# A change to a kernel

A Trainium2 kernel in raw Bass. Each change is traced through the code before it is run; then its result is given, and at the end why.

## The inputs

From the reference program:

~~~python
kernel_name = 'mk_perceiver_d1_seqx_r2_b5b8dc'
~~~

The reference program's inputs, by name, type and shape:

~~~text
x: float32 [2, 128, 2048]
ctx_4096: float32 [2, 2048, 2048]
L0_xattn_x1_scale: float32 [1]
L0_xattn_x1_zp: float32 [1]
L0_xattn_x2_scale: float32 [1]
L0_xattn_x2_zp: float32 [1]
L0_attn_Wq: float32 [2048, 2048]
L0_attn_Wkv: float32 [2048, 128]
L0_attn_Wo: float32 [2048, 2048]
L0_ffn_qweight: int32 [256, 2048]
L0_ffn_qzeros: int32 [16, 256]
L0_ffn_scales: float32 [16, 2048]
L0_ffn_bias: float32 [2048]
~~~

## The kernel

This version passes the check below. Parts that the changes do not touch are left out, as marked.

~~~python
import numpy as np
import concourse.bass as bass
from concourse import mybir
from contextlib import ExitStack
F32 = mybir.dt.float32
F32R = mybir.dt.float32r
BF16 = mybir.dt.bfloat16
U8 = mybir.dt.uint8
U16 = mybir.dt.uint16
I32 = mybir.dt.int32
ALU = mybir.AluOpType
ACT = mybir.ActivationFunctionType
AXX = mybir.AxisListType.X
P = 128
B = 2
D = 2048
KT = D // P
CH = 512
NCH = D // CH
HEADS = 32
DH = D // HEADS
GRP = 4
PAIRS = KT // GRP
UNITS = B * GRP
EPS = 1e-5
QSHIFT = 128.0
MASKED = -3.0e38
RING = 4
Q8 = 8
BITS = 4
GROUPSIZE = 128
QROWS = D * BITS // 32
HALVES = QROWS // P
PACK = 32 // BITS
PER_GROUP = GROUPSIZE // PACK
CTX_TILES = B * KT
GROUPS = D // GROUPSIZE
NPAIR = KT // 2
CBLK = 32
W_Q, W_O, W_F, W_END = 0, 16, 32, 48
USED = list(range(W_O + 3)) + [W_O + 4, W_O + 3] + list(range(W_O + 5, W_END))
def slot_of(w):
    return w % RING if w < W_O else (w - W_O) % (RING + 1)
def before_in_slot(w):
    if w < W_O + RING:
        return w - RING
    return W_O - 1 if w == W_O + RING else w - RING - 1
def slopes():
    start = 2.0 ** (-2.0 ** (-(np.log2(HEADS) - 3)))
    return [float(np.float32(start ** (i + 1))) for i in range(HEADS)]
def perceiver(nc, x, ctx_in, s1, z1, s2, z2, wq, wkv, wo, qweight, qzeros, scales, bias, out):
    ctx_tiles = ctx_in.rearrange("b (t p) n -> (b t) p n", p=P)
    wq_rows = wq.rearrange("(p t) n -> p t n", t=KT)
    wkv_rows = wkv.rearrange("(p t) n -> p t n", t=KT)
    wo_rows = wo.rearrange("(t p) n -> p t n", p=P)
    with ExitStack() as ec:
        def sb(name, shape, dt):
            return ec.enter_context(nc.sbuf_tensor(name, shape, dt))
        def sem(name):
            return ec.enter_context(nc.semaphore(name))
        resid = sb("resid", [P, B, D], F32)
        work = sb("work", [P, B, D], F32)
        with nc.sbuf_tensor("nib_pad", [P, D], F32), nc.sbuf_tensor("nib_a", [P, D], F32) as nib_a:
            pass
        xt_hi = sb("xt_hi", [P, KT, B * P], F32R)
        with nc.sbuf_tensor("raw_fifth", [P, D], F32) as raw_fifth, nc.sbuf_tensor("corr_r", [P, D], F32R) as corr_r:
            pass
        xt_lo = sb("xt_lo", [P, KT, B * P], F32R)
        w_hi = sb("w_hi", [P, RING, D], F32R)
        with nc.sbuf_tensor("raw", [P, RING, D], F32) as raw:
            pass
        w_lo = sb("w_lo", [P, RING, D], F32R)
        with nc.sbuf_tensor("scale", [P, HALVES, D], F32) as scale:
            pass
        alibi = sb("alibi", [P, GRP, 2 * PAIRS, P], F32)
        with nc.sbuf_tensor("a16", [P, B, D], BF16) as a16, nc.sbuf_tensor("a8", [P, B, D], U8) as a8:
            pass
        with nc.sbuf_tensor("kv_pad", [P, D], F32), nc.sbuf_tensor("kv_raw", [P, D], F32) as kv_raw:
            pass
        hd_hi = sb("hd_hi", [P, KT, B * P], F32R)
        with nc.sbuf_tensor("at", [P, KT, B * P], BF16) as at, nc.sbuf_tensor("q16", [P, 2, D], BF16) as q16:
            pass
        hd_lo = sb("hd_lo", [P, KT, B * P], F32R)
        with nc.sbuf_tensor("q8", [P, Q8, D], U8) as q8:
            pass
        with nc.sbuf_tensor("packed", [P, HALVES, D], I32) as packed:
            pass
        qt_hi = sb("qt_hi", [P, B, PAIRS, P], F32R)
        qt_lo = sb("qt_lo", [P, B, PAIRS, P], F32R)
        prob_t = sb("prob_t", [P, 2, 2 * CH], F32)
        with nc.sbuf_tensor("sel", [P, NCH, P], F32) as sel:
            pass
        with nc.sbuf_tensor("scale_hi", [P, HALVES, D], BF16) as scale_hi:
            pass
        k_split = sb("k_split", [P, 2, B, 2, P], F32R)
        sb("scale_end", [P, D // 2], F32)
        kv_t = sb("kv_t", [P, B * P], F32)
        k_t = sb("k_t", [P, B * P], F32)
        v_rows = sb("v_rows", [P, B, DH], F32)
        ident = sb("ident", [P, P], F32)
        ident16 = sb("ident16", [P, P], BF16)
        ones16 = sb("ones16", [P, P], BF16)
        group_of = sb("group_of", [P, HALVES, P], F32R)
        rsum = sb("rsum", [P, B * P], F32R)
        prm_row = sb("prm_row", [1, 4], F32)
        one_cols = sb("one_cols", [1, P], F32)
        prm = sb("prm", [P, 4], F32)
        inv = sb("inv", [P, 4], F32)
        dif = sb("dif", [P, 4], F32)
        ss = sb("ss", [P, 1], F32)
        kdd = sb("kdd", [P, 1], F32)
        rowsum = sb("rowsum", [P, B], F32)
        rowterm = sb("rowterm", [P, B], F32)
        warm = sb("warm", [P, 1], F32)
        eps_col = sb("eps_col", [P, 1], F32)
        stats = sb("stats", [P, B, NCH, 6], F32)
        mv = sb("mv", [P, B, 2], F32)
        var4 = sb("var4", [P, B], F32)
        sd2 = sb("sd2", [P, B], F32)
        nt = sb("nt", [P, 2], F32)
        rstd = sb("rstd", [P, B], F32)
        neg_mx = sb("neg_mx", [P, 2, 8], F32)
        den = sb("den", [P, 2, 8], F32)
        rden = sb("rden", [P, 2, 8], F32)
        part_lo = sb("part_lo", [P, 2], F32)
        one_row = sb("one_row", [P, 1], F32)
        q_rows_at = [work[:, 0, 0:CH], work[:, 0, CH:2 * CH]]
        colsum_at = work[:, 0, 2 * CH:3 * CH]
        prob_slots = [work[:, 1, 0:D // 2], work[:, 1, D // 2:D], work[:, 0, D // 2:D]]
        corr = work[:, 0]
        corr_z = work[:, 1]
        nib_slots = [nib_a[:], work[:, 0], work[:, 1]]
        zraw = kv_t[:].bitcast(I32)
        rsum_t = k_t[:]
        rtmp = kv_t[:]
        kv_hi_t = hd_hi[:].rearrange("p k m -> p (k m)")[:, 0:D]
        kv_lo_t = hd_hi[:].rearrange("p k m -> p (k m)")[:, D:2 * D]
        alibi_flat = alibi[:].rearrange("p g h k -> p g (h k)")
        hi_slots = [w_hi[:, s] for s in range(RING)] + [xt_hi[:].rearrange("p k m -> p (k m)")[:, 0:D]]
        lo_slots = [w_lo[:, s] for s in range(RING)] + [xt_lo[:].rearrange("p k m -> p (k m)")[:, 0:D]]
        raw_slots = [raw[:, s] for s in range(RING)] + [raw_fifth[:]]
        bank = ec.enter_context(nc.psum_tensor("bank", [P, 8, CH], F32))
        x_loaded = [sem(f"x_loaded{b}") for b in range(B)]
        prm_loaded = sem("prm_loaded")
        prm_spread = sem("prm_spread")
        wkv_loaded = sem("wkv_loaded")
        ctx_loaded = [sem(f"ctx_loaded{s}") for s in range(RING)]
        w_loaded = [sem(f"w_loaded{s}") for s in range(RING + 1)]
        packed_loaded = sem("packed_loaded")
        scales_loaded = sem("scales_loaded")
        corr_loaded = sem("corr_loaded")
        bias_loaded = sem("bias_loaded")
        k_dup = sem("k_dup")
        k_zero = sem("k_zero")
        k_hi_set = sem("k_hi_set")
        k_lo_set = sem("k_lo_set")
        stored = sem("stored")
        idents_set = sem("idents_set")
        eps_set = sem("eps_set")
        pool_step = sem("pool_step")
        alibi_set = sem("alibi_set")
        dve_step = sem("dve_step")
        prm_set = sem("prm_set")
        var_set = sem("var_set")
        sd_set = sem("sd_set")
        a16_set = sem("a16_set")
        norm1 = sem("norm1")
        a8_set = sem("a8_set")
        at_done = sem("at_done")
        at_set = sem("at_set")
        ctx_q = sem("ctx_q")
        ctx_c = sem("ctx_c")
        ctx_mm = sem("ctx_mm")
        sel_zero = sem("sel_zero")
        sel_set = sem("sel_set")
        colsum_out = sem("colsum_out")
        ctx_done = sem("ctx_done")
        resid1 = sem("resid1")
        norm_set = sem("norm_set")
        tr_done = sem("tr_done")
        hi_out = sem("hi_out")
        lo_out = sem("lo_out")
        w_hi_set = sem("w_hi_set")
        w_lo_set = sem("w_lo_set")
        f_hi_set = sem("f_hi_set")
        f_lo_set = sem("f_lo_set")
        kv_hi_set = sem("kv_hi_set")
        kv_lo_set = sem("kv_lo_set")
        w_used = sem("w_used")
        q_done = sem("q_done")
        kv_done = sem("kv_done")
        kv_out = sem("kv_out")
        vt_done = sem("vt_done")
        v_out = sem("v_out")
        q_out = sem("q_out")
        qt_done = sem("qt_done")
        qt_hi_out = sem("qt_hi_out")
        qt_lo_out = sem("qt_lo_out")
        score_done = sem("score_done")
        score_out = sem("score_out")
        mx_set = sem("mx_set")
        exp_done = sem("exp_done")
        prob_set = sem("prob_set")
        pt_done = sem("pt_done")
        pt_out_act = sem("pt_out_act")
        pt_out_dve = sem("pt_out_dve")
        av_done = sem("av_done")
        masks_set = sem("masks_set")
        corr_zero = sem("corr_zero")
        corr_set = sem("corr_set")
        corr_hi = sem("corr_hi")
        corr_split = sem("corr_split")
        nib_set = sem("nib_set")
        scale_set = sem("scale_set")
        d8_set = sem("d8_set")
        rs_done = sem("rs_done")
        rs_set = sem("rs_set")
        rs_out = sem("rs_out")
        o_done = sem("o_done")
        resid2 = sem("resid2")
        ffn_done = sem("ffn_done")
        final_set = sem("final_set")
        block = ec.enter_context(nc.Block())
        COLSUM_BANK = (4, 3)
        AT_BANK = 6
        Q_BANK = (0, 4)
        QT_BANK, SCORE_BANK, PROB_BANK, HEADS_BANK = 1, 2, 5, 7
        O_BANK = ((0, 4), (1, 2), (0, 4), (6, 7))
        def tr_bank(n, g):
            if n == 0:
                return g % 3
            return 1 + g % 3 if n == 1 else 4 * (n % B) + g
        def nibble_values(m, e):
            return nib_slots[m % 3].bitcast(BF16).rearrange("p (n e) -> p n e", e=2)[:, :, e]
        def arrivals(w):
            return 16 * sum(slot_of(v) == slot_of(w) for v in range(w + 1))
        def slot_free(engine, w):
            if w >= RING:
                engine.wait_ge(w_used, USED.index(before_in_slot(w)) + 1)
        def attention_over(engine):
            engine.wait_ge(lo_out, 4 * B + UNITS)
        @block.sync
        def _(sp):
            for i, p in enumerate((s1, z1, s2, z2)):
                sp.dma_start(prm_row[0:1, i:i + 1], p.unsqueeze(0)).then_inc(prm_loaded, 16)
            sp.dma_start(resid[:, 0, :], x[0]).then_inc(x_loaded[0], 16)
            for s in range(RING):
                sp.dma_start(raw[:, s, :], ctx_tiles[s]).then_inc(ctx_loaded[s], 16)
            sp.dma_start(resid[:, 1, :], x[1]).then_inc(x_loaded[1], 16)
            for i in range(RING, CTX_TILES):
                if i == KT + 6:
                    sp.wait_ge(a16_set, 2)
                    sp.dma_start(kv_raw[:].rearrange("p (t n) -> p t n", t=KT), wkv_rows).then_inc(wkv_loaded, 16)
                sp.wait_ge(ctx_q, i - RING + 1)
                sp.dma_start(raw[:, i % RING, :], ctx_tiles[i]).then_inc(ctx_loaded[i % RING], 16)
            def load_granule(rows, base, w):
                slot_free(sp, w)
                n, kq = divmod(w - base, 4)
                sp.dma_start(raw_slots[slot_of(w)].rearrange("p (t n) -> p t n", t=4),
                             rows[:, 4 * kq:4 * kq + 4, n * CH:(n + 1) * CH]).then_inc(w_loaded[slot_of(w)], 16)
            for w in range(W_Q, W_O):
                if w < RING:
                    sp.wait_ge(ctx_q, CTX_TILES - RING + w + 1)
                load_granule(wq_rows, W_Q, w)
            for w in range(W_O, W_O + 8):
                load_granule(wo_rows, W_O, w)
            attention_over(sp)
            sp.wait_ge(corr_zero, 1)
            for blk in range(3):
                r = slice(CBLK * blk, CBLK * blk + GROUPS)
                sp.dma_start(zraw[r, :], qzeros).then_inc(corr_loaded, 16)
                sp.dma_start(corr[r, :], scales).then_inc(corr_loaded, 16)
            for w in range(W_O + 8, W_F):
                load_granule(wo_rows, W_O, w)
                if w - W_O in (8, 9):
                    h = w - W_O - 8
                    for i in range(GROUPS // HALVES):
                        g = h * (GROUPS // HALVES) + i
                        sp.dma_start(scale[i * PER_GROUP:(i + 1) * PER_GROUP, h, :],
                                     scales[g:g + 1, :].to_broadcast([PER_GROUP, D])).then_inc(scales_loaded, 16)
                if w - W_O in (10, 11):
                    h = w - W_O - 10
                    sp.dma_start(packed[:, h, :], qweight[h * P:(h + 1) * P, :]).then_inc(packed_loaded, 16)
                if w - W_O == 11:
                    sp.wait_ge(corr_set, 1)
                    for blk in range(2):
                        sp.dma_start(corr[CBLK * blk + GROUPS:CBLK * blk + GROUPS + 1, :],
                                     bias.unsqueeze(0)).then_inc(bias_loaded, 16)
            for b in range(B):
                for n in range(NCH):
                    c = slice(n * CH, (n + 1) * CH)
                    sp.wait_ge(final_set, NCH * b + n + 1)
                    sp.dma_start(out[b, :, c], resid[:, b, c]).then_inc(stored, 16)
            sp.wait_ge(stored, 16 * B * NCH)
        @block.gpsimd
        def _(pool):
            steps = [0]
            def link(ins):
                steps[0] += 1
                ins.then_inc(pool_step, 1)
                pool.wait_ge(pool_step, steps[0])
            nc.gpsimd.memset(one_cols[:], 1.0).then_inc(idents_set, 1)
            nc.gpsimd.memset(eps_col[:], EPS / 4).then_inc(eps_set, 1)
            link(nc.gpsimd.memset(ident16[:], 0.0))
            nc.gpsimd.affine_select(out=ident16[:], in_=ident16[:], compare_op=ALU.not_equal, fill=1.0, base=0,
                                    pattern=[[-1, P]], channel_multiplier=1).then_inc(idents_set, 1)
            nc.gpsimd.memset(ones16[:], 1.0).then_inc(idents_set, 1)
            link(nc.gpsimd.memset(ident[:], 0.0))
            nc.gpsimd.affine_select(out=ident[:], in_=ident[:], compare_op=ALU.not_equal, fill=1.0, base=0,
                                    pattern=[[-1, P]], channel_multiplier=1).then_inc(idents_set, 1)
            kq = kv_t[:, 0:P]
            link(nc.gpsimd.iota(kv_t[:, P:2 * P].bitcast(I32), pattern=[[1, P]], base=0, channel_multiplier=-1))
            link(nc.gpsimd.tensor_copy(kq, kv_t[:, P:2 * P].bitcast(I32)))
            link(nc.gpsimd.affine_select(out=kq, in_=kq, compare_op=ALU.is_ge, fill=MASKED, base=0,
                                         pattern=[[-1, P]], channel_multiplier=1))
            sl = slopes()
            for h in range(HEADS):
                g, r = divmod(h, 2 * PAIRS)
                last = nc.gpsimd.tensor_scalar(alibi[:, g, r, :], kq, sl[h], None, ALU.mult)
            last.then_inc(alibi_set, 1)
            pool.wait_ge(alibi_set, 1)
            wide = kv_t[:].rearrange("p (h c) -> p h c", h=HALVES)
            link(nc.gpsimd.memset(wide, 0.0))
            for h in range(HALVES):
                for blk in range(3):
                    c0 = CBLK * blk + h * (GROUPS // HALVES)
                    own = wide[:, h, c0:c0 + GROUPS // HALVES]
                    link(nc.gpsimd.memset(own, 1.0))
                    link(nc.gpsimd.affine_select(out=own, in_=own, compare_op=ALU.is_ge, fill=0.0, base=0,
                                                 pattern=[[-PER_GROUP, GROUPS // HALVES]], channel_multiplier=1))
                    link(nc.gpsimd.affine_select(out=own, in_=own, compare_op=ALU.is_ge, fill=0.0,
                                                 base=PER_GROUP - 1, pattern=[[PER_GROUP, GROUPS // HALVES]],
                                                 channel_multiplier=-1))
            nc.gpsimd.tensor_copy(group_of[:], wide).then_inc(masks_set, 1)
            link(nc.gpsimd.memset(part_lo[:], 0.0))
            link(nc.gpsimd.memset(part_lo[CBLK:2 * CBLK, 0:1], -1.0))
            link(nc.gpsimd.memset(part_lo[2 * CBLK:3 * CBLK, 1:2], -1.0))
            link(nc.gpsimd.memset(one_row[:], 0.0))
            for blk in range(2):
                pool.wait_ge(masks_set, 1 + blk)
                nc.gpsimd.affine_select(out=one_row[:], in_=one_row[:], compare_op=ALU.not_equal, fill=1.0,
                                        base=-(CBLK * blk + GROUPS), pattern=[[0, 1]],
                                        channel_multiplier=1).then_inc(masks_set, 1)
            pool.wait_ge(ctx_done, B * NCH)
            nc.gpsimd.memset(k_split[:].bitcast(F32), 0.0).then_inc(k_zero, 1)
            attention_over(pool)
            link(nc.gpsimd.memset(zraw.bitcast(F32), 0.0))
            nc.gpsimd.memset(corr, 0.0).then_inc(corr_zero, 1)
        @block.scalar
        def _(act):
            def sqrt_of(n):
                b = n % B
                act.wait_ge(var_set, n + 1)
                nc.scalar.activation(sd2[:, b:b + 1], mv[:, b, 1:2], ACT.Sqrt, bias=eps_col[:],
                                     scale=0.25).then_inc(sd_set, 1)
            def round_ctx(i):
                act.wait_ge(ctx_loaded[i % RING], 16 * (i // RING + 1))
                if i >= Q8:
                    act.wait_ge(ctx_c, i - Q8 + 1)
                nc.scalar.activation(q8[:, i % Q8], raw[:, i % RING, :], ACT.Identity, bias=prm[:, 3:4],
                                     scale=inv[:, 2:3]).then_inc(ctx_q, 1)
            def quantise_rows(b):
                act.wait_ge(norm1, b + 1)
                nc.scalar.activation(a8[:, b], work[:, b, :], ACT.Identity, bias=prm[:, 1:2],
                                     scale=inv[:, 0:1]).then_inc(a8_set, 1)
            def upper(n, g):
                b = n % B
                to = xt_hi if n < B else hd_hi
                act.wait_ge(tr_done, 4 * n + g + 1)
                nc.scalar.activation(to[:, 4 * g:4 * g + 4, b * P:(b + 1) * P],
                                     bank[:, tr_bank(n, g), :].rearrange("p (t m) -> p t m", t=4),
                                     ACT.Copy).then_inc(hi_out, 1)
            def upper_w(w):
                s = slot_of(w)
                act.wait_ge(w_loaded[s], arrivals(w))
                nc.scalar.activation(hi_slots[s], raw_slots[s], ACT.Copy).then_inc(w_hi_set, 1)
            def q_rows(u):
                n, b = divmod(u, B)
                if b == 0:
                    act.wait_ge(q_done, n + 1)
                else:
                    act.wait_ge(w_used, USED.index(W_Q + 4 * n + 3) + 1)
                if u >= 2:
                    act.wait_ge(qt_done, u - 1)
                nc.scalar.activation(q_rows_at[u % 2], bank[:, Q_BANK[u % B], :], ACT.Copy).then_inc(q_out, 1)
            def q_t_hi(u):
                act.wait_ge(qt_done, u + 1)
                if u >= 2:
                    act.wait_ge(score_done, u - 1)
                nc.scalar.activation(qt_hi[:, u % B], bank[:, QT_BANK, :].rearrange("p (t m) -> p t m", t=4),
                                     ACT.Copy).then_inc(qt_hi_out, 1)
            def exps(u):
                act.wait_ge(mx_set, u + 1)
                prob = prob_slots[u % 3]
                for h in range(2 * PAIRS):
                    c = slice(h * P, (h + 1) * P)
                    ins = nc.scalar.activation(prob[:, c], prob[:, c], ACT.Exp, scale=-1.0,
                                               bias=neg_mx[:, u % 2, h:h + 1], accum_out=den[:, u % 2, h:h + 1])
                ins.then_inc(exp_done, 1)
            def probs_t_out(u):
                act.wait_ge(pt_done, 2 * u + 1)
                if u >= 2:
                    act.wait_ge(av_done, u - 1)
                nc.scalar.activation(prob_t[:, u % 2, 0:CH], bank[:, PROB_BANK, :], ACT.Copy).then_inc(pt_out_act, 1)
            def heads_hi(u):
                g, b = divmod(u, B)
                act.wait_ge(av_done, u + 1)
                nc.scalar.activation(hd_hi[:, 4 * g:4 * g + 4, b * P:(b + 1) * P],
                                     bank[:, HEADS_BANK, :].rearrange("p (t m) -> p t m", t=4),
                                     ACT.Copy).then_inc(hi_out, 1)
# ... lines 411 to 482 left out
            def less_eight(m):
                act.wait_ge(nib_set, m + 1)
                values = nib_slots[m % 3]
                nc.scalar.activation(values.bitcast(BF16), values.bitcast(U16), ACT.Copy,
                                     bias=-8.0).then_inc(d8_set, 1)
            for w in range(W_O + 6, W_O + 14):
                upper_w(w)
            act.wait_ge(bias_loaded, 16 * 2)
            nc.scalar.activation(corr_r[:], corr, ACT.Copy).then_inc(corr_hi, 1)
            upper_w(W_O + 14)
            upper_w(W_O + 15)
            less_eight(0)
            sqrt_of(4)
# ... lines 496 to 502 left out
            nc.scalar.activation(rsum_t.bitcast(F32R), bank[:, 7, 0:B * P], ACT.Identity,
                                 bias=one_row[:]).then_inc(rs_set, 1)
            for m in range(2, NPAIR):
                less_eight(m)
        @block.vector
        def _(dve):
            steps = [0]
            def link(ins):
                steps[0] += 1
                ins.then_inc(dve_step, 1)
                dve.wait_ge(dve_step, steps[0])
            def moments(b, ins):
                link(ins)
                nc.vector.bn_aggr(mv[:, b, :], stats[:, b].rearrange("p c s -> p (c s)")).then_inc(var_set, 1)
            def stats_of(b, n):
                return nc.vector.bn_stats(stats[:, b, n, :], resid[:, b, n * CH:(n + 1) * CH])
            def reciprocal_sd(n):
                b = n % B
                dve.wait_ge(var_set, n + 1)
                nc.vector.tensor_scalar(var4[:, b:b + 1], mv[:, b, 1:2], 0.25, EPS / 4, ALU.mult, ALU.add)
                dve.wait_ge(sd_set, n + 1)
                link(nc.vector.reciprocal(nt[:, 0:1], sd2[:, b:b + 1]))
                link(nc.vector.scalar_tensor_tensor(out=nt[:, 1:2], in0=nt[:, 0:1], scalar=var4[:, b:b + 1],
                                                    in1=sd2[:, b:b + 1], op0=ALU.mult, op1=ALU.add))
                link(nc.vector.reciprocal(rstd[:, b:b + 1], nt[:, 1:2]))
            def normalise(b):
                return nc.vector.tensor_scalar(work[:, b, :], resid[:, b, :], mv[:, b, 0:1], rstd[:, b:b + 1],
                                               ALU.subtract, ALU.mult)
            def remainder(n, g):
                b = n % B
                hi, lo = (xt_hi, xt_lo) if n < B else (hd_hi, hd_lo)
                dve.wait_ge(hi_out, 4 * n + g + 1 + (0 if n < B else UNITS))
                nc.vector.tensor_tensor(lo[:, 4 * g:4 * g + 4, b * P:(b + 1) * P],
                                        bank[:, tr_bank(n, g), :].rearrange("p (t m) -> p t m", t=4),
                                        hi[:, 4 * g:4 * g + 4, b * P:(b + 1) * P].bitcast(F32),
                                        ALU.subtract).then_inc(lo_out, 1)
            def remainder_w(w):
                s = slot_of(w)
                dve.wait_ge(w_hi_set, w + 1)
                nc.vector.tensor_tensor(lo_slots[s], raw_slots[s], hi_slots[s].bitcast(F32),
                                        ALU.subtract).then_inc(w_lo_set, 1)
# ... lines 544 to 549 left out
            def selector():
                dve.wait_ge(prm_set, 1)
                nc.vector.memset(sel[:], 0.0).then_inc(sel_zero, 1)
                dve.wait_ge(sel_zero, 1)
                for n in range(NCH):
                    r = slice(P // NCH * n, P // NCH * n + 1)
                    ins = nc.vector.tensor_scalar(sel[r, n, :], sel[r, n, :], dif[r, 1:2], None, ALU.add)
                ins.then_inc(sel_set, 1)
            def first_moments(b):
                dve.wait_ge(x_loaded[b], 16)
                for n in range(NCH):
                    ins = stats_of(b, n)
                moments(b, ins)
            def normalise_first(b):
                reciprocal_sd(b)
                normalise(b).then_inc(norm1, 1)
            def shift_first(b):
                dve.wait_ge(a8_set, b + 1)
                nc.vector.tensor_scalar(a16[:, b, :], a8[:, b, :], -QSHIFT, None, ALU.add, ALU.add,
                                        accum_out=rowsum[:, b:b + 1]).then_inc(a16_set, 1)
                dve.wait_ge(a16_set, b + 1)
            def add_row_term(b):
                link(nc.vector.tensor_scalar(rowterm[:, b:b + 1], rowsum[:, b:b + 1], dif[:, 3:4], kdd[:],
                                             ALU.mult, ALU.add))
                link(nc.vector.tensor_scalar(rowterm[:, b:b + 1], rowterm[:, b:b + 1], ss[:], None, ALU.mult))
                link(nc.vector.tensor_scalar(resid[:, b, :], resid[:, b, :], rowterm[:, b:b + 1], None, ALU.add))
            def first_t_out(b):
                dve.wait_ge(at_done, b + 1)
                for h in range(2):
                    nc.vector.tensor_copy(at[:, 8 * h:8 * h + 8, b * P:(b + 1) * P],
                                          bank[:, AT_BANK + h, :].bitcast(BF16).rearrange("p (t m) -> p t m", t=8)
                                          ).then_inc(at_set, 1)
            def convert_ctx(i):
                dve.wait_ge(ctx_q, i + 1)
                if i >= 2:
                    dve.wait_ge(ctx_mm, i - 1)
                nc.vector.tensor_scalar(q16[:, i % 2], q8[:, i % Q8], -QSHIFT, None, ALU.add).then_inc(ctx_c, 1)
            def colsums(b):
                dve.wait_ge(ctx_mm, KT * (b + 1))
                if b == 1:
                    dve.wait_ge(tr_done, 4)
                nc.vector.tensor_copy(colsum_at, bank[:, COLSUM_BANK[b], :]).then_inc(colsum_out, 1)
            def first_residual(b, n):
                c = slice(n * CH, (n + 1) * CH)
                dve.wait_ge(ctx_done, NCH * b + n + 1)
                nc.vector.scalar_tensor_tensor(out=resid[:, b, c], in0=bank[:, 4 * b + n, :], scalar=ss[:],
                                               in1=resid[:, b, c], op0=ALU.mult, op1=ALU.add).then_inc(resid1, 1)
                dve.wait_ge(resid1, NCH * b + n + 1)
                return stats_of(b, n)
# ... lines 599 to 634 left out
                convert_ctx(KT + i)
            for g in range(4):
                remainder(0, g)
                if g < 3:
                    convert_ctx(KT + 8 + g)
            for i in range(11, 14):
                convert_ctx(KT + i)
            dve.wait_ge(kv_hi_set, 1)
            nc.vector.tensor_tensor(kv_lo_t, kv_raw[:], kv_hi_t.bitcast(F32), ALU.subtract).then_inc(kv_lo_set, 1)
            convert_ctx(KT + 14)
            convert_ctx(KT + 15)
            colsums(1)
            remainder_w(0)
            for n in range(NCH):
                ins = first_residual(1, n)
            moments(1, ins)
            remainder_w(1)
            reciprocal_sd(3)
            normalise(1).then_inc(norm_set, 1)
            remainder_w(2)
            for g in range(4):
                remainder(1, g)
            remainder_w(3)
            remainder_w(4)
            dve.wait_ge(kv_done, 1)
            dve.wait_ge(masks_set, 1)
            nc.vector.tensor_copy(kv_t[:], bank[:, HEADS_BANK, 0:B * P]).then_inc(kv_out, 1)
            dve.wait_ge(vt_done, 1)
            nc.vector.tensor_copy(v_rows[:], bank[:, HEADS_BANK, B * P:B * P + B * DH].rearrange("p (b d) -> p b d", b=B)
                                  ).then_inc(v_out, 1)
            dve.wait_ge(k_hi_set, 2)
            for a in range(2):
                half = slice(a * DH, (a + 1) * DH)
                nc.vector.tensor_tensor(k_split[half, 1, :, a, :],
                                        k_t[half, :].rearrange("p (b k) -> p b k", b=B),
                                        k_split[half, 0, :, a, :].bitcast(F32),
                                        ALU.subtract).then_inc(k_lo_set, 1)
            remainder_w(5)
            def q_t_lo(u):
                dve.wait_ge(qt_hi_out, u + 1)
                nc.vector.tensor_tensor(qt_lo[:, u % B], bank[:, QT_BANK, :].rearrange("p (t m) -> p t m", t=4),
                                        qt_hi[:, u % B].bitcast(F32), ALU.subtract).then_inc(qt_lo_out, 1)
            def biased_scores(u):
                g = u // B
                prob = prob_slots[u % 3]
                dve.wait_ge(score_done, u + 1)
                if u >= 3:
                    dve.wait_ge(pt_done, 2 * (u - 2))
                if u == 0:
                    dve.wait_ge(alibi_set, 1)
                for a in range(2):
                    ins = nc.vector.scalar_tensor_tensor(out=prob[:, a * CH:(a + 1) * CH],
                                                         in0=bank[:, SCORE_BANK + a, :], scalar=-DH ** -0.5,
                                                         in1=alibi_flat[:, g, a * CH:(a + 1) * CH],
                                                         op0=ALU.mult, op1=ALU.subtract)
                ins.then_inc(score_out, 1)
            def maxima(u):
                dve.wait_ge(score_out, u + 1)
                nc.vector.tensor_reduce(neg_mx[:, u % 2, :], prob_slots[u % 3].rearrange("p (h k) -> p h k", k=P), AXX,
                                        ALU.min).then_inc(mx_set, 1)
            def over_sum(u):
                dve.wait_ge(exp_done, u + 1)
                link(nc.vector.reciprocal(rden[:, u % 2, :], den[:, u % 2, :]))
                heads = prob_slots[u % 3].rearrange("p (h k) -> p h k", k=P)
                nc.vector.tensor_tensor(heads, heads, rden[:, u % 2, :].unsqueeze(2).to_broadcast([P, 2 * PAIRS, P]),
                                        ALU.mult).then_inc(prob_set, 1)
            def probs_t_out(u):
                dve.wait_ge(pt_done, 2 * u + 2)
                if u >= 2:
                    dve.wait_ge(av_done, u - 1)
                nc.vector.tensor_copy(prob_t[:, u % 2, CH:2 * CH], bank[:, PROB_BANK + 1, :]).then_inc(pt_out_dve, 1)
            def heads_lo(u):
                g, b = divmod(u, B)
                dve.wait_ge(hi_out, 4 * B + u + 1)
                nc.vector.tensor_tensor(hd_lo[:, 4 * g:4 * g + 4, b * P:(b + 1) * P],
                                        bank[:, HEADS_BANK, :].rearrange("p (t m) -> p t m", t=4),
                                        hd_hi[:, 4 * g:4 * g + 4, b * P:(b + 1) * P].bitcast(F32),
                                        ALU.subtract).then_inc(lo_out, 1)
            for n in range(1, NCH + 1):
                ua, ub = 2 * n - 2, 2 * n - 1
                if n >= 2:
                    heads_lo(ua - 1)
                q_t_lo(ua)
                remainder_w(4 * n + 2)
                q_t_lo(ub)
                biased_scores(ua)
                maxima(ua)
                remainder_w(4 * n + 3)
                biased_scores(ub)
                maxima(ub)
                over_sum(ua)
                remainder_w(4 * n + 4)
                probs_t_out(ua)
                over_sum(ub)
                remainder_w(4 * n + 5)
                heads_lo(ua)
                probs_t_out(ub)
            heads_lo(UNITS - 1)
            def second_residual(n, b):
                c = slice(n * CH, (n + 1) * CH)
                if b == 0:
                    dve.wait_ge(o_done, n + 1)
                else:
                    dve.wait_ge(w_used, USED.index(W_O + 4 * n + 3) + 1)
                nc.vector.tensor_tensor(resid[:, b, c], bank[:, O_BANK[n][b], :], resid[:, b, c],
                                        ALU.add).then_inc(resid2, 1)
                dve.wait_ge(resid2, B * n + b + 1)
                return stats_of(b, n)
            def nibbles(m):
                h, s = divmod(m, 4)
                dve.wait_ge(packed_loaded, 16 * (h + 1))
                if m == 1:
                    dve.wait_ge(tr_done, 4 * 3)
                elif m == 2:
                    dve.wait_ge(tr_done, 4 * 4)
                elif m >= 3:
                    dve.wait_ge(f_lo_set, 2 * (m - 3) + 2)
                nc.vector.tensor_scalar(nib_slots[m % 3].bitcast(I32), packed[:, h, :], BITS * s, 0x000F000F,
                                        ALU.logical_shift_right, ALU.bitwise_and).then_inc(nib_set, 1)
            def ffn_upper(j):
                m, e = divmod(j, 2)
                dve.wait_ge(d8_set, m + 1)
                slot_free(dve, W_F + j)
                nc.vector.tensor_tensor(hi_slots[slot_of(W_F + j)], nibble_values(m, e), scale_hi[:, m // 4, :],
                                        ALU.mult).then_inc(f_hi_set, 1)
            def ffn_lower(j):
                m, e = divmod(j, 2)
                nc.vector.tensor_tensor(lo_slots[slot_of(W_F + j)], nibble_values(m, e), scale[:, m // 4, :],
                                        ALU.mult).then_inc(f_lo_set, 1)
            second_residual(0, 0)
            remainder_w(W_O + 6)
            second_residual(0, 1)
            remainder_w(W_O + 7)
            dve.wait_ge(corr_loaded, 16 * 6)
            rows = slice(0, 3 * CBLK)
            zi = corr_z[rows, :].bitcast(I32)
            for j in range(PACK):
                ins = nc.vector.tensor_scalar(zi.rearrange("p (n j) -> p n j", j=PACK)[:, :, j], zraw[rows, :],
                                              BITS * j, 15, ALU.logical_shift_right, ALU.bitwise_and)
            link(ins)
            remainder_w(W_O + 8)
            link(nc.vector.tensor_scalar(corr_z[rows, :], zi, -1.0, 7.0, ALU.mult, ALU.add))
            nc.vector.tensor_tensor(corr[rows, :], corr[rows, :], corr_z[rows, :], ALU.mult).then_inc(corr_set, 1)
            remainder_w(W_O + 9)
            second_residual(1, 0)
            second_residual(1, 1)
            for h in range(HALVES):
                remainder_w(W_O + 10 + h)
                dve.wait_ge(scales_loaded, 16 * (GROUPS // HALVES) * (h + 1))
                link(nc.vector.tensor_copy(scale_hi[:, h], scale[:, h]))
                nc.vector.tensor_tensor(scale[:, h], scale[:, h], scale_hi[:, h], ALU.subtract).then_inc(scale_set, 1)
            remainder_w(W_O + 12)
            nibbles(0)
            remainder_w(W_O + 13)
            second_residual(2, 0)
            second_residual(2, 1)
            remainder_w(W_O + 14)
            dve.wait_ge(corr_hi, 1)
            nc.vector.scalar_tensor_tensor(out=corr_r[:], in0=corr_r[:].bitcast(F32), scalar=part_lo[:, 0:1],
                                           in1=corr, op0=ALU.mult, op1=ALU.add).then_inc(corr_split, 1)
            remainder_w(W_O + 15)
            dve.wait_ge(scale_set, HALVES)
            ffn_upper(0)
            ffn_lower(0)
            moments(0, second_residual(3, 0))
            reciprocal_sd(4)
            dve.wait_ge(corr_split, 1)
            normalise(0).then_inc(norm_set, 1)
            ffn_upper(1)
            for g in range(4):
                remainder(2, g)
            nibbles(1)
            ffn_lower(1)
            moments(1, second_residual(3, 1))
            reciprocal_sd(5)
            normalise(1).then_inc(norm_set, 1)
            ffn_upper(2)
            for g in range(4):
                remainder(3, g)
            ffn_lower(2)
            nibbles(2)
            dve.wait_ge(rs_set, 1)
            link(nc.vector.tensor_scalar(rtmp, bank[:, 7, 0:B * P], one_row[:], None, ALU.add))
            nc.vector.scalar_tensor_tensor(out=rsum[:], in0=rsum_t, scalar=part_lo[:, 1:2], in1=rtmp,
                                           op0=ALU.mult, op1=ALU.add).then_inc(rs_out, 1)
            for j in range(3, KT):
                ffn_upper(j)
                ffn_lower(j)
                if j % 2 == 0 and 3 <= j // 2 + 1 < NPAIR:
                    nibbles(j // 2 + 1)
            for b in range(B):
                for n in range(NCH):
                    c = slice(n * CH, (n + 1) * CH)
                    dve.wait_ge(ffn_done, NCH * b + n + 1)
                    nc.vector.tensor_tensor(resid[:, b, c], bank[:, 4 * b + n, :], resid[:, b, c],
                                            ALU.add).then_inc(final_set, 1)
        @block.tensor
        def _(pe):
            mm = nc.tensor.matmul
            def first_transposes(b):
                pe.wait_ge(a16_set, b + 1)
                for k in range(KT):
                    ins = nc.tensor.transpose(bank[:, AT_BANK + k // 8, :].bitcast(BF16)[:, (k % 8) * P:(k % 8 + 1) * P],
                                              a16[:, b, k * P:(k + 1) * P], ident16[:])
                ins.then_inc(at_done, 1)
            def ctx_tile(b, k):
                i = KT * b + k
                start, stop = k == 0, k == KT - 1
                pe.wait_ge(ctx_c, i + 1)
                for n in range(NCH):
                    mm(bank[:, 4 * b + n, :], at[:, k, b * P:(b + 1) * P], q16[:, i % 2, n * CH:(n + 1) * CH],
                       start=start, stop=False)
                if start and b == 1:
                    pe.wait_ge(resid1, NCH)
                for n in range(NCH):
                    r = P // NCH * n
                    ins = mm(bank[r:r + P // NCH, COLSUM_BANK[b], :], ones16[:, 0:P // NCH],
                             q16[:, i % 2, n * CH:(n + 1) * CH], start=start, stop=stop)
                ins.then_inc(ctx_mm, 1)
            def zero_point(b):
                pe.wait_ge(colsum_out, b + 1)
                for n in range(NCH):
                    mm(bank[:, 4 * b + n, :], sel[:, n, :], colsum_at, start=False,
                       stop=True).then_inc(ctx_done, 1)
            def transposes(n):
                b = n % B
                pe.wait_ge(norm_set, n + 1)
                for t in range(KT):
                    g = t // 4
                    if n < B:
                        rows = work[:, b, :].rearrange("m (p t) -> m t p", t=KT)[:, t, :]
                    else:
                        h, r = divmod(t, PACK)
                        j = r // 2 + 4 * (r % 2)
                        rows = work[:, b, :].rearrange("m (h p j) -> m h j p", h=HALVES, j=PACK)[:, h, j, :]
                    if n < B and t == 12:
                        pe.wait_ge(lo_out, 4 * n + 1)
                    if n == 1 and t == 0:
                        pe.wait_ge(colsum_out, B)
                    ins = nc.tensor.transpose(bank[:, tr_bank(n, g), (t % 4) * P:(t % 4 + 1) * P], rows, ident[:])
                    if t % 4 == 3:
                        ins.then_inc(tr_done, 1)
            def three_products(out_bank, x_hi, x_lo, w, c, first, last):
                hi, lo = hi_slots[slot_of(w)], lo_slots[slot_of(w)]
                mm(bank[:, out_bank, :], x_hi, hi[:, c], start=first, stop=False)
                mm(bank[:, out_bank, :], x_hi, lo[:, c], start=False, stop=False)
                return mm(bank[:, out_bank, :], x_lo, hi[:, c], start=False, stop=last)
            def q_granule(w, b):
                n, kq = divmod(w - W_Q, 4)
                pe.wait_ge(w_lo_set, w + 1)
                if n == 0:
                    pe.wait_ge(lo_out, 4 * (b + 1))
                    if b == 1:
                        pe.wait_ge(resid1, B * NCH)
                elif kq == 0:
                    pe.wait_ge(q_out, B * (n - 1) + b + 1)
                for t in range(4):
                    k, m = 4 * kq + t, slice(b * P, (b + 1) * P)
                    ins = three_products(Q_BANK[b], xt_hi[:, k, m], xt_lo[:, k, m], w, slice(t * CH, (t + 1) * CH),
                                         k == 0, k == KT - 1)
                if b == B - 1:
                    ins.then_inc(w_used, 1)
                elif kq == 3:
                    ins.then_inc(q_done, 1)
            def keys_values():
                pe.wait_ge(kv_lo_set, 1)
                pe.wait_ge(lo_out, 8)
                pe.wait_ge(resid1, B * NCH)
                for k in range(KT):
                    c = slice(k * P, (k + 1) * P)
                    for left, right, first, last in ((kv_hi_t, xt_hi, True, False), (kv_hi_t, xt_lo, False, False),
                                                     (kv_lo_t, xt_hi, False, True)):
                        ins = mm(bank[:, HEADS_BANK, 0:B * P], left[:, c], right[:, k, :],
                                 start=first and k == 0, stop=last and k == KT - 1)
                ins.then_inc(kv_done, 1)
            def value_rows():
                pe.wait_ge(kv_out, 1)
                for b in range(B):
                    ins = nc.tensor.transpose(bank[:, HEADS_BANK, B * P + b * DH:B * P + (b + 1) * DH],
                                              kv_t[DH:P, b * P:(b + 1) * P], ident[DH:P, DH:P])
                ins.then_inc(vt_done, 1)
            def q_transposes(u):
                pe.wait_ge(q_out, u + 1)
                if u == 0:
                    pe.wait_ge(lo_out, 4 * B)
                else:
                    pe.wait_ge(qt_lo_out, u)
                for t in range(4):
                    ins = nc.tensor.transpose(bank[:, QT_BANK, t * P:(t + 1) * P],
                                              q_rows_at[u % 2][:, t * P:(t + 1) * P], ident[:])
                ins.then_inc(qt_done, 1)
# ... lines 926 to 939 left out
            def probs_t(u):
                pe.wait_ge(prob_set, u + 1)
                if u >= 1:
                    pe.wait_ge(pt_out_act, u)
                    pe.wait_ge(pt_out_dve, u)
                for a in range(2):
                    for t in range(PAIRS):
                        h = a * PAIRS + t
                        ins = nc.tensor.transpose(bank[:, PROB_BANK + a, t * P:(t + 1) * P],
                                                  prob_slots[u % 3][:, h * P:(h + 1) * P], ident[:])
                    ins.then_inc(pt_done, 1)
            def attend(u):
                pe.wait_ge(pt_out_act, u + 1)
                pe.wait_ge(pt_out_dve, u + 1)
                if u == 0:
                    pe.wait_ge(v_out, 1)
                else:
                    pe.wait_ge(lo_out, 4 * B + u)
                for a in range(2):
                    ins = mm(bank[a * DH:(a + 1) * DH, HEADS_BANK, :], v_rows[:, u % B, :],
                             prob_t[:, u % 2, :].rearrange("p (t a q) -> p a t q", t=PAIRS, a=2)[:, a],
                             start=True, stop=True)
                ins.then_inc(av_done, 1)
            def o_granule(i, b):
                n, kq = divmod(i, 4)
                w = W_O + i
                pe.wait_ge(w_lo_set, w + 1)
                if n == 0:
# ... lines 968 to 984 left out
            def row_sums():
                pe.wait_ge(masks_set, 3)
                pe.wait_ge(lo_out, 4 * B + UNITS + 8)
                for k in range(KT):
                    for part in (hd_hi, hd_lo):
                        ins = mm(bank[:, 7, 0:B * P], group_of[:, k // PACK, :], part[:, k, :],
                                 start=k == 0 and part is hd_hi, stop=k == KT - 1 and part is hd_lo)
                ins.then_inc(rs_done, 1)
            def f_granule(j, b):
                w, m = W_F + j, slice(b * P, (b + 1) * P)
                hi, lo = hi_slots[slot_of(w)], lo_slots[slot_of(w)]
                pe.wait_ge(f_hi_set, j + 1)
# ... lines 997 to 1008 left out
            def correction():
                for b in range(B):
                    for n in range(NCH):
                        mm(bank[:, 4 * b + n, :], rsum[:, b * P:(b + 1) * P], corr_r[:, n * CH:(n + 1) * CH],
                           start=False, stop=False)
# ... lines 1014 to 1110 left out
_INS = ['x', 'ctx_4096', 'L0_xattn_x1_scale', 'L0_xattn_x1_zp', 'L0_xattn_x2_scale', 'L0_xattn_x2_zp',
        'L0_attn_Wq', 'L0_attn_Wkv', 'L0_attn_Wo', 'L0_ffn_qweight', 'L0_ffn_qzeros', 'L0_ffn_scales', 'L0_ffn_bias']
def kernel(**inputs):
# ... lines 1114 to 1119 left out
    for name in _INS:
        a = _np.ascontiguousarray(inputs[name])
        arrays[f"in_{name}"] = a
        args.append(nc.dram_tensor(f"in_{name}", a.shape, _mybir.dt.from_np(a.dtype), kind="ExternalInput").ap())
    args.append(nc.dram_tensor("out_x", (B, P, D), _mybir.dt.float32, kind="ExternalOutput").ap())
# ... lines 1125 to 1128 left out
~~~

## The check

Each version is built for the chip and then run in the instruction-level simulator with its race detector on. The run must end, and the outputs must be finite and agree with the reference within bounds. A version can fail by a data race, a semaphore race, a deadlock, NaN or inf, wrong values, a read of memory that it has not written, or a refusal by the build. The simulator fills memory that was never written with NaN and refuses most reads of bytes that still belong to an earlier tile.

## Change 1, to the kernel above

~~~diff
--- before.py
+++ after.py
@@ -262,7 +262,7 @@
                 if w < RING:
                     sp.wait_ge(ctx_q, CTX_TILES - RING + w + 1)
                 load_granule(wq_rows, W_Q, w)
-            for w in range(W_O, W_O + 8):
+            for w in range(W_O, W_O + 11):
                 load_granule(wo_rows, W_O, w)
             attention_over(sp)
             sp.wait_ge(corr_zero, 1)
@@ -270,22 +270,21 @@
                 r = slice(CBLK * blk, CBLK * blk + GROUPS)
                 sp.dma_start(zraw[r, :], qzeros).then_inc(corr_loaded, 16)
                 sp.dma_start(corr[r, :], scales).then_inc(corr_loaded, 16)
-            for w in range(W_O + 8, W_F):
-                load_granule(wo_rows, W_O, w)
-                if w - W_O in (8, 9):
-                    h = w - W_O - 8
-                    for i in range(GROUPS // HALVES):
-                        g = h * (GROUPS // HALVES) + i
-                        sp.dma_start(scale[i * PER_GROUP:(i + 1) * PER_GROUP, h, :],
-                                     scales[g:g + 1, :].to_broadcast([PER_GROUP, D])).then_inc(scales_loaded, 16)
-                if w - W_O in (10, 11):
-                    h = w - W_O - 10
-                    sp.dma_start(packed[:, h, :], qweight[h * P:(h + 1) * P, :]).then_inc(packed_loaded, 16)
-                if w - W_O == 11:
-                    sp.wait_ge(corr_set, 1)
-                    for blk in range(2):
-                        sp.dma_start(corr[CBLK * blk + GROUPS:CBLK * blk + GROUPS + 1, :],
-                                     bias.unsqueeze(0)).then_inc(bias_loaded, 16)
+            for h in range(HALVES):
+                load_granule(wo_rows, W_O, W_O + 11 + h)
+                for i in range(GROUPS // HALVES):
+                    g = h * (GROUPS // HALVES) + i
+                    sp.dma_start(scale[i * PER_GROUP:(i + 1) * PER_GROUP, h, :],
+                                 scales[g:g + 1, :].to_broadcast([PER_GROUP, D])).then_inc(scales_loaded, 16)
+            load_granule(wo_rows, W_O, W_O + 13)
+            sp.dma_start(packed[:, 0, :], qweight[0:P, :]).then_inc(packed_loaded, 16)
+            sp.wait_ge(corr_set, 1)
+            for blk in range(2):
+                sp.dma_start(corr[CBLK * blk + GROUPS:CBLK * blk + GROUPS + 1, :],
+                             bias.unsqueeze(0)).then_inc(bias_loaded, 16)
+            load_granule(wo_rows, W_O, W_O + 14)
+            load_granule(wo_rows, W_O, W_O + 15)
+            sp.dma_start(packed[:, 1, :], qweight[P:2 * P, :]).then_inc(packed_loaded, 16)
             for b in range(B):
                 for n in range(NCH):
                     c = slice(n * CH, (n + 1) * CH)
@@ -764,7 +763,8 @@
             second_residual(0, 0)
             remainder_w(W_O + 6)
             second_residual(0, 1)
-            remainder_w(W_O + 7)
+            for i in range(7, 11):
+                remainder_w(W_O + i)
             dve.wait_ge(corr_loaded, 16 * 6)
             rows = slice(0, 3 * CBLK)
             zi = corr_z[rows, :].bitcast(I32)
@@ -772,20 +772,17 @@
                 ins = nc.vector.tensor_scalar(zi.rearrange("p (n j) -> p n j", j=PACK)[:, :, j], zraw[rows, :],
                                               BITS * j, 15, ALU.logical_shift_right, ALU.bitwise_and)
             link(ins)
-            remainder_w(W_O + 8)
             link(nc.vector.tensor_scalar(corr_z[rows, :], zi, -1.0, 7.0, ALU.mult, ALU.add))
             nc.vector.tensor_tensor(corr[rows, :], corr[rows, :], corr_z[rows, :], ALU.mult).then_inc(corr_set, 1)
-            remainder_w(W_O + 9)
             second_residual(1, 0)
             second_residual(1, 1)
             for h in range(HALVES):
-                remainder_w(W_O + 10 + h)
+                remainder_w(W_O + 11 + h)
                 dve.wait_ge(scales_loaded, 16 * (GROUPS // HALVES) * (h + 1))
                 link(nc.vector.tensor_copy(scale_hi[:, h], scale[:, h]))
                 nc.vector.tensor_tensor(scale[:, h], scale[:, h], scale_hi[:, h], ALU.subtract).then_inc(scale_set, 1)
-            remainder_w(W_O + 12)
+            remainder_w(W_O + 13)
             nibbles(0)
-            remainder_w(W_O + 13)
             second_residual(2, 0)
             second_residual(2, 1)
             remainder_w(W_O + 14)
~~~

### Trace

1. Hunks in order.
   - SP, first: the loop before `attention_over(sp)` now loads W_O..W_O+10 (w 16..26), not only to 23. Touches `raw_slots`, `w_loaded`, `w_used`.
   - SP, second: corr DMAs stay. Then 27, scale half 0, 28, scale half 1, 29, `packed[:, 0]`, wait `corr_set`, two bias rows, 30, 31, `packed[:, 1]`.
   - DVE, first: `remainder_w` 23..26 all precede the `corr_loaded` wait.
   - DVE, second: remainders 24 and 25 leave the correction; 27 and 28 go with the scale halves; 29 precedes `nibbles(0)`.

2. Slots. `slot_of(w)` for w>=16 is (w-16)%5, so 24→3, 25→4, 26→0, 27→1, 28→2, 29→3, 30→4, 31→0. The `before_in_slot` values are 19, 20, 21, 22, 23, 24, 25, 26. `USED` has 20 at index 19, 19 at index 20, and each w>=21 at index w. The `w_used` thresholds are therefore 21, 20, 22, 23, 24, 25, 26, 27.

3. Do the early loads of 24..26 overwrite live data? `load_granule` begins with `slot_free(sp, w)`, and `raw` occupies the bytes of `w_lo`, as `raw_fifth` occupies the first half of `xt_lo`. For 24 the wait is `w_used` 21, met after granules 20 and 19 by the order in `USED`. PE's reads of both hi and lo are thus over, and through `pe.wait_ge(w_lo_set, w + 1)` so are the earlier ACT and DVE accesses. Granule 25 needs only 20, already covered by 21. Granule 26 needs 22, after granule 21. Moving them ahead of `attention_over` removes no needed ordering, because `slot_free` names the last reader.

4. Can SP stick on load 24, 25 or 26? Granule 19 is kq=3 and needs heads from the last units. DVE emits `heads_lo(UNITS - 1)` before its `second_residual(0, 0)`, and needs nothing of SP beyond loads through 21: the loop's remainders run 6..21 (n=4 gives 18..21). `w_lo_set` is then 22, enough for PE granule 21, so `w_used` can reach 22. The wait lines of `o_granule` and the PE call order are partly left out; granule 21 is n=1 in banks (1, 2), attention banks finished by then. SP passes 26, then `attention_over` (`lo_out` 16), and Pool supplies `corr_zero` after the same count.

5. DVE side. `second_residual(0, 0)` takes `o_done` 1; remainder 22 needs load 22, already issued in the first loop (before=17). `second_residual(0, 1)` waits `w_used` 21. Remainders 23..26 wait `w_hi_set` 24..27; ACT runs `for w in range(W_O + 6, W_O + 14): upper_w(w)` and has 24..26 from SP without any corr event. No cycle. Next is `corr_loaded` 96: six DMAs issued after load 26, which has no dependency on DVE beyond step 4. It closes.

6. SP between corr and `corr_set`: load 27 needs `w_used` 23 (PE 22, `w_lo_set` 23, supplied by remainder 22); load 28 needs 24 (remainder 23); load 29 needs 25, that is PE granule 24, with `w_lo_set` 25. Granule 24 is n=2, banks (0, 4), whose earlier contents are n=0, read by `second_residual(0, 0)` and `(0, 1)`. DVE has done all of these before its corr wait. So SP reaches `sp.wait_ge(corr_set, 1)`, and DVE reaches `corr_set` without anything later than the corr DMAs. Had granule 24 needed `second_residual(1, ...)`, that too follows corr on DVE and needs only granules 20..23 from PE, so even then there is no circle.

7. ACT: after `upper_w(29)` it waits `bias_loaded` 32 while `upper_w(30)` is behind it. SP issues bias after `corr_set`, before loads 30 and 31, so ACT's blocking does not block bias. Load 30 needs `w_used` 26 (granule 25, `w_lo_set` 26) and load 31 needs 27 (granule 26, `w_lo_set` 27); remainders 25 and 26 are early. Good.

8. DVE later trips. h=0: remainder 27, then `scales_loaded` 128, both from SP before `corr_set`. h=1: 28, then 256. Then 29, then `nibbles(0)` on `packed_loaded` 16, issued just after load 29. `second_residual(2, 0)` and `(2, 1)` need granules through 27, whose `w_lo_set` 28 exists. Remainder 30 needs ACT past bias; `corr_hi` follows 29 on ACT; remainder 31 last. The sequence of `w_lo_set` remains 22, 23, ..., 31, each w once, so PE's count-based waits still name the right slots.

9. Is a counted DMA semaphore met by the wrong increments? The Trainium skill's DMA page warns that two DMAs in flight on one semaphore can satisfy a lower threshold early. `packed[:, 0]` and `packed[:, 1]` share `packed_loaded`, and `nibbles(0)` waits 16. Does the change widen this? Previously they were separated by load 27, now by the `corr_set` wait, bias and loads 30 and 31. Neither spacing proves the first landed, so the theoretical exposure remains, but the checked version had the same pair on the same SP queue with less between and passed, which shows how this checker counts them. `scales_loaded` keeps its sixteen DMAs and thresholds 128 and 256. `w_loaded[3]` gets load 29 only after `w_used` 25, so load 24 was already consumed. No new mixture is created.

10. Aliases. `scale` lies over `alibi`, whose final DVE read precedes `heads_lo(7)`; scale DMAs follow `attention_over`. `packed[:, 0]` lies over `qt_hi` and `qt_lo`, `packed[:, 1]` over `prob_t`: all PE reads end before `lo_out` 16. `zraw` is `kv_t`, reset by Pool and written by SP after `corr_zero`. `scale_hi` covers `k_split`, written after attention. `nib_a` is the second half of `xt_hi`; slot 4 uses only the first half, so loads 25 and 30 and `nibbles(0)` are disjoint.

11. Correction bytes: bias rows 16 and 48 are in rows 0..95, multiplied before `corr_set`; the DMA follows that wait, and ACT's read of all `corr` follows `bias_loaded` 32. Values are unchanged. Is `corr_r` (second half of `xt_lo`) touched by load 30 in `raw_fifth`? That is the first half, so they are disjoint.

12. PSUM: DVE may read banks 1 and 2 for n=1 later than before, while PE fills 0 and 4. Transposes for n=2 reuse banks 0..3 only after `norm_set` 3, which follows all second residuals for b=0 and also (1,1), (2,1) in DVE order. No clash on printed lines.

13. FFN start: `ffn_upper(0)` is w=32, slot 1, before=27, so `w_used` 28, reached by `second_residual(2, 1)`. `packed[:, 1]` is first needed at `nibbles(4)`, which waits 32; SP issues it after load 31, which depends only on granule 26. No loop forms.

14. Weighing: every operand shape is unchanged and only order moves. The riskiest new access is load 24 into slot 3 ahead of `attention_over`, closed by `slot_free(sp, w)` at `w_used` 21. The riskiest wait is load 29 ahead of `corr_set`, closed by remainder 24 now preceding corr. The forecast is a pass, with a small remainder for the hidden PE order and the shared DMA counts.

Verdict before the run: it passes the check (chance of passing: 92 in 100).

### Result

The version failed with a semaphore race.

~~~text
SemaphoreRace: DVE (I-1213) waits for semaphore $115 scales_loaded >= 128, which can be met by SP (I-184) (incremented it to 16), SP (I-185) (incremented it to 32), SP (I-186) (incremented it to 48), SP (I-187) (incremented it to 64), SP (I-188) (incremented it to 80), SP (I-189) (incremented it to 96), SP (I-190) (incremented it to 112), SP (I-191) (incremented it to 128) and also by SP (I-194) (incremented it to 144), SP (I-195) (incremented it to 160), SP (I-196) (incremented it to 176), SP (I-197) (incremented it to 192), SP (I-198) (incremented it to 208), SP (I-199) (incremented it to 224), SP (I-200) (incremented it to 240), SP (I-201) (incremented it to 256): on hardware the wait may pass after either.
~~~

## Trying a fix

DVE waits for `scales_loaded` >= 128 for half 0. I-184 to I-191 bring 128; I-194 to I-201 are half 1's eight DMAs, up to 256. SP issues half 1 after load 28 without waiting for half 0 or for DVE's read, so its increments follow neither. Before the change, `remainder_w(W_O + 10)`, fed by a load issued after both halves, preceded the wait; likely that made all sixteen arrivals known. Now `remainder_w(W_O + 11 + h)` precedes it, and load 27 is issued before half 0. `packed_loaded` has the same slip: `nibbles(0)` waits for 16 while `packed[:, 1]`, issued after load 31, adds 16. Each half must have its own count. A semaphore per half does that and leaves the new load order alone.

~~~diff
--- before.py
+++ after.py
@@ -147,6 +147,6 @@
         ctx_loaded = [sem(f"ctx_loaded{s}") for s in range(RING)]
         w_loaded = [sem(f"w_loaded{s}") for s in range(RING + 1)]
-        packed_loaded = sem("packed_loaded")
-        scales_loaded = sem("scales_loaded")
+        packed_loaded = [sem(f"packed_loaded{h}") for h in range(HALVES)]
+        scales_loaded = [sem(f"scales_loaded{h}") for h in range(HALVES)]
         corr_loaded = sem("corr_loaded")
         bias_loaded = sem("bias_loaded")
@@ -276,7 +276,7 @@
                     g = h * (GROUPS // HALVES) + i
                     sp.dma_start(scale[i * PER_GROUP:(i + 1) * PER_GROUP, h, :],
-                                 scales[g:g + 1, :].to_broadcast([PER_GROUP, D])).then_inc(scales_loaded, 16)
+                                 scales[g:g + 1, :].to_broadcast([PER_GROUP, D])).then_inc(scales_loaded[h], 16)
             load_granule(wo_rows, W_O, W_O + 13)
-            sp.dma_start(packed[:, 0, :], qweight[0:P, :]).then_inc(packed_loaded, 16)
+            sp.dma_start(packed[:, 0, :], qweight[0:P, :]).then_inc(packed_loaded[0], 16)
             sp.wait_ge(corr_set, 1)
             for blk in range(2):
@@ -285,5 +285,5 @@
             load_granule(wo_rows, W_O, W_O + 14)
             load_granule(wo_rows, W_O, W_O + 15)
-            sp.dma_start(packed[:, 1, :], qweight[P:2 * P, :]).then_inc(packed_loaded, 16)
+            sp.dma_start(packed[:, 1, :], qweight[P:2 * P, :]).then_inc(packed_loaded[1], 16)
             for b in range(B):
                 for n in range(NCH):
@@ -742,5 +742,5 @@
             def nibbles(m):
                 h, s = divmod(m, 4)
-                dve.wait_ge(packed_loaded, 16 * (h + 1))
+                dve.wait_ge(packed_loaded[h], 16)
                 if m == 1:
                     dve.wait_ge(tr_done, 4 * 3)
@@ -779,5 +779,5 @@
             for h in range(HALVES):
                 remainder_w(W_O + 11 + h)
-                dve.wait_ge(scales_loaded, 16 * (GROUPS // HALVES) * (h + 1))
+                dve.wait_ge(scales_loaded[h], 16 * (GROUPS // HALVES))
                 link(nc.vector.tensor_copy(scale_hi[:, h], scale[:, h]))
                 nc.vector.tensor_tensor(scale[:, h], scale[:, h], scale_hi[:, h], ALU.subtract).then_inc(scale_set, 1)
~~~

Each scale semaphore now ends at 128 and each packed one at 16, exactly what its waits ask, so no other increment can stand in. SP's and DVE's orders stay the same, so no new wait cycle arises. Two more semaphores are allocated, and the message's number 115 suggests room below 256. What remains is a left-out use of either name, or a later race that this one hid. Chance of passing: 88 in 100.

The patched version passed the check.

The run confirms that the scale race is gone and that the new load order passes; the patched version was not run on a chip. The patch cures the fault and gives up no overlap, only two more semaphores. "Each half must have its own count" is too strong: a wait for a later load queued behind both halves was likely enough before. The `packed_loaded` hunks were not tested alone, and no further place to mend shows.

## Why change 1 failed

An increment left out of a wait's count is safe if it is ordered after the wait, or after the increments that the wait counted. The Trainium skill's DMA page gives the ground: two DMAs in flight on one semaphore can fill a lower threshold. Before the change, the arrival of load 26, and of load 28 for `nibbles(0)`, likely protected these waits. A chip could be harmed: `scale[:, 0]` may be read before it lands.

The trace in hindsight. Step 9 went wrong. It raised the right question, then closed it with "the checked version had the same pair on the same SP queue with less between and passed", and for `scales_loaded` only noted that its "thresholds 128 and 256" were kept. It weighed the spacing between the DMAs and did not ask which load DVE had seen before each wait. The DVE hunks move just that: `remainder_w(W_O + 10 + h)` becomes `remainder_w(W_O + 11 + h)`, and load 29, ahead of which no packed DMA is now queued, takes the place of load 28 before `nibbles(0)`.

"No new mixture is created" is therefore false. Step 8 also took `scales_loaded` 128 as the arrival of half 0, which the count does not prove. The slots and `w_used` thresholds of step 2 recount correctly, and the patched version kept the change's order of loads.

To carry over. When DMA batches share a semaphore and loads are reordered around them, check for each partial-count wait whether every increment of a later batch is ordered after the wait or after the increments that it counts. If neither holds, ask whether the arrival of a load queued behind both batches had protected the wait, and whether the change moves that load.
